# Gated graph recurrence, masked attention, graph convolutions and layer norms

A Trainium2 kernel in raw Bass, and a series of changes to it. Each change is traced through the code, then its result is given.

The kernel handles 32 graphs as 16 pairs. The front lane runs two recurrent steps of pair `p` while the back lane runs the third step, attention and two graph convolutions of pair `q = p - 1`. Most fp32 products are made of three float32r matmuls over a high and a low part: the tensor engine writes `ps0` and `ps1` of each lane (two PSUM banks each), scalar copies out the high part and vector subtracts to get the low part. Gpsimd computes the kept part of the state, the powers and the bias adds, and sync moves pairs in and out. Each engine but sync runs `body(0, None)`, then bodies with both lanes, then `body(None, LAST)`. Counting semaphores with thresholds computed from the pair or step index order the lanes' buffers across engines.

## The inputs

The reference program's inputs, by name, type and shape:

~~~text
x: float32 [32, 256, 256]
adj: float32 [256, 256]
L0_gnn_w3_w: float32 [256, 512]
L0_gnn_w3_b: float32 [256]
L0_gnn_u3_w: float32 [256, 256]
L0_gnn_u3_b: float32 [256]
L0_gnn_w4_w: float32 [256, 512]
L0_gnn_w4_b: float32 [256]
L0_gnn_w5_w: float32 [256, 512]
L0_gnn_w5_b: float32 [256]
L0_gnn_u5_w: float32 [256, 256]
L0_gnn_u5_b: float32 [256]
L1_gnn_Wq: float32 [256, 256]
L1_gnn_Wk: float32 [256, 256]
L1_gnn_Wv: float32 [256, 256]
L2_gnn_weight: float32 [256, 256]
L2_gnn_bias: float32 [256]
L3_gnn_weight: float32 [256, 256]
L3_gnn_bias: float32 [256]
~~~

## The kernel

This version passes the check below.

~~~python
from contextlib import ExitStack
from types import SimpleNamespace
import concourse.bass as bass
from concourse import mybir
P = 128
F32 = mybir.dt.float32
F32R = mybir.dt.float32r
ALU = mybir.AluOpType
ACT = mybir.ActivationFunctionType
AX = mybir.AxisListType
EPS = 1e-5
TINY = 1.1754944e-38
def build(nc, x, adj, w3_w, w3_b, u3_w, u3_b, w4_w, w4_b, w5_w, w5_b, u5_w, u5_b, wq, wk, wv,
          l2_w, l2_b, l3_w, l3_b, out):
    B, N, D = x.shape
    C = N // P
    G = 2
    T = G * N
    PAIRS = B // G
    assert N == D and C == 2 and T == 512
    LAST = PAIRS - 1
    x_pairs = x.rearrange("(q g) (c p) d -> q p g c d", g=G, p=P)
    out_pairs = out.rearrange("(q g) (c p) d -> q p g c d", g=G, p=P)
    with ExitStack() as ctx:
        def sb(name, shape, dt=F32):
            return ctx.enter_context(nc.sbuf_tensor(name, shape, dt))
        def sem(name):
            return ctx.enter_context(nc.semaphore(name))
        def split_matrix(name):
            return SimpleNamespace(hi=sb(name + "_hi", [P, C, D], F32R), lo=sb(name + "_lo", [P, C, D], F32R))
        adjT = split_matrix("adjT")
        norm_adjT = split_matrix("norm_adjT")
        w3T = split_matrix("w3T")
        w4T = split_matrix("w4T")
        w5T = split_matrix("w5T")
        u3T = split_matrix("u3T")
        u5T = split_matrix("u5T")
        wvT = split_matrix("wvT")
        wqk = split_matrix("wqk")
        w2s = split_matrix("w2s")
        w3s = split_matrix("w3s")
        ident = sb("ident", [P, P])
        adj_nat = sb("adj_nat", [P, C, N])
        ones = sb("ones", [P, 1])
        neg_half = sb("neg_half", [P, 2 * C])
        bias_in = sb("bias_in", [P, 5, C])
        bias_z = sb("bias_z", [P, C])
        bias_r = sb("bias_r", [P, C])
        bias_c = sb("bias_c", [P, C])
        bias_out = sb("bias_out", [P, 2, D])
        deg = sb("deg", [P, C])
        deg_floor = sb("deg_floor", [P, C])
        deg_pos = sb("deg_pos", [P, C])
        deg_pow = sb("deg_pow", [P, C])
        deg_inv = sb("deg_inv", [P, C])
        def make_state(n):
            return SimpleNamespace(
                feat=sb(f"{n}_feat", [P, C, T]), feat_hi=sb(f"{n}_feat_hi", [P, C, T], F32R),
                feat_lo=sb(f"{n}_feat_lo", [P, C, T], F32R), node_hi=sb(f"{n}_node_hi", [P, G, C, D], F32R),
                node_lo=sb(f"{n}_node_lo", [P, G, C, D], F32R),
                s_feat=sem(f"{n}_s_feat"), s_feat_hi=sem(f"{n}_s_feat_hi"), s_feat_lo=sem(f"{n}_s_feat_lo"),
                s_turned=sem(f"{n}_s_turned"), s_node_hi=sem(f"{n}_s_node_hi"), s_node_lo=sem(f"{n}_s_node_lo"))
        state_f, state_b = make_state("hf"), make_state("hb")
        def make_lane(n, state):
            lane = SimpleNamespace(
                state=state,
                ps0=ctx.enter_context(nc.psum_tensor(f"{n}_ps0", [P, 2, T], F32)),
                ps1=ctx.enter_context(nc.psum_tensor(f"{n}_ps1", [P, 2, T], F32)),
                a_hi=sb(f"{n}_a_hi", [P, C, T], F32R), a_lo=sb(f"{n}_a_lo", [P, C, T], F32R),
                gate=sb(f"{n}_gate", [P, C, T]),
                rh_hi=sb(f"{n}_rh_hi", [P, C, T], F32R), rh_lo=sb(f"{n}_rh_lo", [P, C, T], F32R),
                z=sb(f"{n}_z", [P, C, T]),
                kept=sb(f"{n}_kept", [P, C, T]),
                cand=sb(f"{n}_cand", [P, C, T]))
            for s in ("mixed", "a_hi", "a_lo", "base", "base_kept", "reset", "reset_arg", "r", "rh", "rh_hi",
                      "rh_lo", "update", "z", "zh", "kept", "cand", "tanh", "zc"):
                lane.__dict__["s_" + s] = sem(f"{n}_s_{s}")
            return lane
        front, back = make_lane("f", state_f), make_lane("b", state_b)
        def per_graph(t):
            return t[:].rearrange("p c (k n) -> p c k n", k=C)
        x_front = sb("x_front", [P, G, C, D])
        x_back = sb("x_back", [P, G, C, D])
        h3 = back.cand
        summed = sb("summed", [P, G, C, D])
        normed = sb("normed", [P, G, C, D])
        skip = sb("skip", [P, G, C, D])
        result = sb("result", [P, G, C, D])
        x_hi, x_lo = per_graph(back.a_hi), per_graph(back.a_lo)
        y_hi, y_lo = per_graph(back.rh_hi), per_graph(back.rh_lo)
        v_hi, v_lo = sb("v_hi", [P, G, C, D], F32R), sb("v_lo", [P, G, C, D], F32R)
        rel, rel_sq = per_graph(back.gate), per_graph(back.z)
        rel_hi, rel_lo = sb("rel_hi", [P, G, C, N], F32R), sb("rel_lo", [P, G, C, N], F32R)
        stats = sb("stats", [P, G, C, 6])
        moments = sb("moments", [P, G, C, 2])
        pad = sb("pad", [P, 1])
        var_eps = sb("var_eps", [P, G, C])
        rstd = sb("rstd", [P, G, C])
        norm_sq = sb("norm_sq", [P, G, C])
        norm_inv = sb("norm_inv", [P, G, C])
        w3_nat, w4_nat, w5_nat = back.gate[:], back.z[:], back.kept[:]
        flat = lambda t: t[:].rearrange("p g c d -> p (g c) d")
        u3_nat, u5_nat = flat(x_back)[:, 0:C], flat(x_back)[:, C:2 * C]
        wq_nat, wk_nat = flat(summed)[:, 0:C], flat(summed)[:, C:2 * C]
        wv_nat, w2_nat = flat(normed)[:, 0:C], flat(normed)[:, C:2 * C]
        w3s_nat = flat(skip)[:, 0:C]
        adj_rows, norm_full = flat(result)[:, 0:C], flat(result)[:, C:2 * C]
        s_x_front, s_x_back, s_stored = sem("s_x_front"), sem("s_x_back"), sem("s_stored")
        s_load = {n: sem("s_load_" + n) for n in ("adj", "u3", "w4", "w3", "w5", "u5", "qk", "v", "l23", "bias")}
        s_consts, s_bias, s_halves = sem("s_consts"), sem("s_bias"), sem("s_halves")
        s_deg, s_deg_pow, s_rows, s_norm_full = sem("s_deg"), sem("s_deg_pow"), sem("s_rows"), sem("s_norm_full")
        s_prep, s_prep_hi, s_prep_lo = sem("s_prep"), sem("s_prep_hi"), sem("s_prep_lo")
        s_in_turned = sem("s_in_turned")
        s_h3, s_h3_turned = sem("s_h3"), sem("s_h3_turned")
        s_sum, s_stats, s_moments, s_var, s_rstd, s_normed = (
            sem("s_sum"), sem("s_stats"), sem("s_moments"), sem("s_var"), sem("s_rstd"), sem("s_normed"))
        s_x1_turned, s_x1_hi, s_x1_lo = sem("s_x1_turned"), sem("s_x1_hi"), sem("s_x1_lo")
        s_y, s_y_hi, s_y_lo = sem("s_y"), sem("s_y_hi"), sem("s_y_lo")
        s_v, s_v_hi, s_v_lo = sem("s_v"), sem("s_v_hi"), sem("s_v_lo")
        s_rel, s_masked, s_rel_hi, s_rel_sq, s_rel_lo = (
            sem("s_rel"), sem("s_masked"), sem("s_rel_hi"), sem("s_rel_sq"), sem("s_rel_lo"))
        s_norm, s_norm_sq, s_norm_inv, s_attended = sem("s_norm"), sem("s_norm_sq"), sem("s_norm_inv"), sem("s_attended")
        s_x_hi, s_x_lo, s_skip = sem("s_x_hi"), sem("s_x_lo"), sem("s_skip")
        s_ax, s_ax_hi, s_ax_lo, s_conv = sem("s_ax"), sem("s_ax_hi"), sem("s_ax_lo"), sem("s_conv")
        def upto(n, k=1):
            return 2 * n + k + 1
        def ln(q, j, g):
            return 8 * q + 2 * j + g + 1
        def conv(q, j, g=1):
            return 4 * q + 2 * j + g + 1
        prepared = [adjT, u3T, w4T, w3T, w5T, u5T, wvT, wqk, norm_adjT]
        def prep_bank(i):
            ps = (back.ps0, back.ps1)[i // 2 % 2]
            return ps[:, i % 2, :].rearrange("p (c n) -> p c n", c=C)
        block = ctx.enter_context(nc.Block())
        @block.sync
        def _(sp):
            def rows(w):
                return w.rearrange("(c p) d -> p c d", p=P)
            sp.dma_start(adj_nat[:], rows(adj)).then_inc(s_load["adj"], 16)
            sp.dma_start(x_front[:], x_pairs[0]).then_inc(s_x_front, 16)
            sp.dma_start(u3_nat, rows(u3_w)).then_inc(s_load["u3"], 16)
            sp.dma_start(w4_nat, rows(w4_w)).then_inc(s_load["w4"], 16)
            sp.dma_start(w3_nat, rows(w3_w)).then_inc(s_load["w3"], 16)
            sp.dma_start(w5_nat, rows(w5_w)).then_inc(s_load["w5"], 16)
            sp.dma_start(u5_nat, rows(u5_w)).then_inc(s_load["u5"], 16)
            sp.dma_start(wv_nat, rows(wv)).then_inc(s_load["v"], 16)
            sp.dma_start(wq_nat, rows(wq)).then_inc(s_load["qk"], 16)
            sp.dma_start(wk_nat, rows(wk)).then_inc(s_load["qk"], 16)
            sp.dma_start(w2_nat, rows(l2_w)).then_inc(s_load["l23"], 16)
            sp.dma_start(w3s_nat, rows(l3_w)).then_inc(s_load["l23"], 16)
            def load_front(p):
                sp.wait_ge(s_in_turned, upto(p - 1))
                sp.wait_ge(state_f.s_node_lo, upto(2 * p - 2))
                sp.dma_start(x_front[:], x_pairs[p]).then_inc(s_x_front, 16)
            def load_back(q):
                sp.wait_ge(s_sum, ln(q - 1, 0, 1))
                sp.dma_start(x_back[:], x_pairs[q]).then_inc(s_x_back, 16)
            def store(q):
                sp.wait_ge(s_normed, ln(q, 3, 1))
                sp.dma_start(out_pairs[q], result[:]).then_inc(s_stored, 16)
            load_front(1)
            sp.wait_ge(s_prep, 6)
            sp.dma_start(x_back[:], x_pairs[0]).then_inc(s_x_back, 16)
            with sp.Fori(1, LAST) as p:
                load_front(p + 1)
                load_back(p)
                store(p - 1)
            load_back(LAST)
            store(LAST - 1)
            store(LAST)
            sp.wait_ge(s_stored, 16 * PAIRS)
        @block.gpsimd
        def _(pool):
            pool.memset(ident[:], 0.0).then_inc(s_consts, 1)
            pool.memset(ones[:], 1.0).then_inc(s_consts, 1)
            pool.memset(neg_half[:], -0.5).then_inc(s_consts, 1)
            pool.wait_ge(s_consts, 3)
            pool.affine_select(out=ident[:], in_=ident[:], compare_op=ALU.not_equal, fill=1.0, base=0,
                               pattern=[[-1, P]], channel_multiplier=1).then_inc(s_consts, 1)
            for i, b in enumerate((w3_b, u3_b, w4_b, w5_b, u5_b)):
                pool.dma_start(bias_in[:, i, :], b.rearrange("(c p) -> p c", p=P),
                               allow_slow_non_contiguous=True).then_inc(s_load["bias"], 16)
            for i, b in enumerate((l2_b, l3_b)):
                pool.dma_start(bias_out[:, i, :], b.partition_broadcast(P)).then_inc(s_load["bias"], 16)
            pool.wait_ge(s_deg, 3)
            pool.tensor_tensor(deg_pow[:], deg_floor[:], neg_half[:, 0:C], ALU.pow).then_inc(s_deg_pow, 1)
            def keep(L, n):
                S = L.state
                pool.wait_ge(S.s_feat, upto(n))
                for k in range(C):
                    pool.wait_ge(L.s_z, upto(n, k))
                    pool.tensor_tensor(L.kept[:, k], L.z[:, k], S.feat[:, k], ALU.mult).then_inc(L.s_zh, 1)
                for k in range(C):
                    pool.wait_ge(L.s_zh, upto(n, k))
                    pool.tensor_tensor(L.kept[:, k], S.feat[:, k], L.kept[:, k], ALU.subtract).then_inc(L.s_kept, 1)
            def inverse_std(q, j, g):
                pool.wait_ge(s_var, ln(q, j, g))
                pool.tensor_tensor(rstd[:, g], var_eps[:, g], neg_half[:, 0:C], ALU.pow).then_inc(s_rstd, 1)
            def inverse_norm(q):
                pool.wait_ge(s_norm_sq, q + 1)
                pool.tensor_tensor(norm_inv[:].rearrange("p g c -> p (g c)"), norm_sq[:].rearrange("p g c -> p (g c)"),
                                   neg_half[:], ALU.pow).then_inc(s_norm_inv, 1)
            def add_bias(q, j, g):
                pool.wait_ge(s_normed, ln(q, j + 1, g))
                for c in range(C):
                    ins = pool.tensor_tensor(skip[:, g, c], normed[:, g, c], bias_out[:, j], ALU.add)
                ins.then_inc(s_skip, 1)
            def body(p, q):
                if q is not None:
                    keep(back, q)
                if p is not None:
                    keep(front, 2 * p)
                if q is not None:
                    for g in range(G):
                        inverse_std(q, 0, g)
                    inverse_norm(q)
                    for g in range(G):
                        inverse_std(q, 1, g)
                    for g in range(G):
                        add_bias(q, 0, g)
                if p is not None:
                    keep(front, 2 * p + 1)
                if q is not None:
                    for g in range(G):
                        inverse_std(q, 2, g)
                    for g in range(G):
                        add_bias(q, 1, g)
                    for g in range(G):
                        inverse_std(q, 3, g)
            pool.wait_ge(s_load["bias"], 16 * 7)
            body(0, None)
            with pool.Fori(1, PAIRS) as p:
                body(p, p - 1)
            body(None, LAST)
        @block.tensor
        def _(pe):
            def product(bank, stationary, moving, start=True, stop=True):
                terms = [(s, m) for (sh, sl), (mh, ml) in zip(stationary, moving)
                         for s, m in ((sh, mh), (sh, ml), (sl, mh))]
                for i, (s, m) in enumerate(terms):
                    last = pe.matmul(bank, s, m, start=start and i == 0, stop=stop and i == len(terms) - 1,
                                     skip_group_check=True)
                return last
            def columns(m, k):
                return [(m.hi[:, c, k * P:(k + 1) * P], m.lo[:, c, k * P:(k + 1) * P]) for c in range(C)]
            def whole(m):
                return [(m.hi[:, c, :], m.lo[:, c, :]) for c in range(C)]
            def graph_columns(hi, lo, g, k):
                return [(hi[:, g, c, k * P:(k + 1) * P], lo[:, g, c, k * P:(k + 1) * P]) for c in range(C)]
            def graph_whole(hi, lo, g):
                return [(hi[:, g, c, :], lo[:, g, c, :]) for c in range(C)]
            def turn_matrix(i, src):
                bank = prep_bank(i)
                for k in range(C):
                    for c in range(C):
                        last = pe.transpose(bank[:, k, c * P:(c + 1) * P], src[:, c, k * P:(k + 1) * P], ident[:])
                last.then_inc(s_prep, 1)
            pe.wait_ge(s_consts, 4)
            pe.wait_ge(s_load["adj"], 16)
            turn_matrix(0, adj_nat)
            pe.wait_ge(s_load["u3"], 16)
            turn_matrix(1, u3_nat)
            pe.wait_ge(s_halves, 1)
            turn_matrix(2, w4_nat)
            pe.wait_ge(s_halves, 2)
            turn_matrix(3, w3_nat)
            pe.wait_ge(s_halves, 3)
            pe.wait_ge(s_prep_lo, 1)
            turn_matrix(4, w5_nat)
            pe.wait_ge(s_load["u5"], 16)
            pe.wait_ge(s_prep_lo, 2)
            turn_matrix(5, u5_nat)
            def prepare_back():
                pe.wait_ge(s_load["v"], 16)
                pe.wait_ge(s_prep_lo, 3)
                turn_matrix(6, wv_nat)
                pe.wait_ge(s_load["qk"], 32)
                pe.wait_ge(s_prep_lo, 4)
                bank = prep_bank(7)
                for k in range(C):
                    for c in range(C):
                        last = pe.matmul(bank[:, k, :], wq_nat[:, c, k * P:(k + 1) * P], wk_nat[:, c, :],
                                         start=c == 0, stop=c == C - 1)
                last.then_inc(s_prep, 1)
                pe.wait_ge(s_rows, 1)
                pe.wait_ge(s_prep_lo, 5)
                turn_matrix(8, adj_rows)
            def turn_input(p):
                pe.wait_ge(s_x_front, 16 * p + 16)
                pe.wait_ge(front.s_z, 4 * p)
                for k in range(C):
                    for g in range(G):
                        for c in range(C):
                            last = pe.transpose(front.ps0[:, k, g * N + c * P:g * N + (c + 1) * P],
                                                x_front[:, g, c, k * P:(k + 1) * P], ident[:])
                    last.then_inc(s_in_turned, 1)
            def mix(L, n, turned=0):
                S = L.state
                pe.wait_ge(S.s_node_lo, upto(n))
                pe.wait_ge(L.s_tanh, 2 * n)
                if L is back:
                    pe.wait_ge(s_ax_lo, 4 * n)
                else:
                    pe.wait_ge(state_b.s_node_lo, turned)
                for k in range(C):
                    for g in range(G):
                        last = product(L.ps1[:, k, g * N:(g + 1) * N],
                                       graph_columns(S.node_hi, S.node_lo, g, k), whole(adjT))
                    last.then_inc(L.s_mixed, 1)
            def base(L, n):
                S = L.state
                pe.wait_ge(S.s_feat_lo, upto(n))
                if L is back:
                    pe.wait_ge(s_sum, 8 * n)
                for k in range(C):
                    product(L.ps0[:, k], columns(u3T, k), [(S.feat_hi[:, c], S.feat_lo[:, c]) for c in range(C)],
                            ).then_inc(L.s_base, 1)
            def mixed(L):
                return [(L.a_hi[:, c], L.a_lo[:, c]) for c in range(C)]
            def reset(L, n):
                pe.wait_ge(L.s_a_lo, upto(n))
                for k in range(C):
                    product(L.ps1[:, k], columns(w4T, k), mixed(L)).then_inc(L.s_reset, 1)
            def update(L, n):
                for k in range(C):
                    pe.wait_ge(L.s_base_kept, upto(n, k))
                    product(L.ps0[:, k], columns(w3T, k), mixed(L), start=False).then_inc(L.s_update, 1)
            def candidate_mixed(L, n):
                for k in range(C):
                    pe.wait_ge(L.s_reset_arg, upto(n, k))
                    product(L.ps1[:, k], columns(w5T, k), mixed(L), stop=False)
            def candidate_reset(L, n):
                pe.wait_ge(L.s_rh_lo, upto(n))
                for k in range(C):
                    product(L.ps1[:, k], columns(u5T, k), [(L.rh_hi[:, c], L.rh_lo[:, c]) for c in range(C)],
                            start=False).then_inc(L.s_cand, 1)
            def turn(L, n, source, ready, count, done):
                pe.wait_ge(ready, count)
                for g in range(G):
                    for c in range(C):
                        for k in range(C):
                            last = pe.transpose(L.ps1[:, g, c * D + k * P:c * D + (k + 1) * P],
                                                source[:, k, g * N + c * P:g * N + (c + 1) * P], ident[:])
                    last.then_inc(done, 1)
            def turn_x1(q, g):
                pe.wait_ge(s_normed, ln(q, 0, g))
                for k in range(C):
                    for c in range(C):
                        last = pe.transpose(back.ps1[:, g, k * N + c * P:k * N + (c + 1) * P],
                                            normed[:, g, c, k * P:(k + 1) * P], ident[:])
                last.then_inc(s_x1_turned, 1)
            def keys(q, g):
                pe.wait_ge(s_x1_lo, upto(q, g))
                for k in range(C):
                    last = product(back.ps0[:, g, k * N:(k + 1) * N], columns(wqk, k), graph_whole(x_hi, x_lo, g))
                last.then_inc(s_y, 1)
            def values(q, g):
                for c in range(C):
                    last = product(back.ps1[:, g, c * D:(c + 1) * D], graph_columns(x_hi, x_lo, g, c), whole(wvT))
                last.then_inc(s_v, 1)
            def relate(q, g):
                pe.wait_ge(s_y_lo, upto(q, g))
                for c in range(C):
                    last = product(back.ps0[:, g, c * N:(c + 1) * N], graph_columns(x_hi, x_lo, g, c),
                                   graph_whole(y_hi, y_lo, g))
                last.then_inc(s_rel, 1)
            def sum_squares(q, g):
                pe.wait_ge(s_v_lo, upto(q, g))
                pe.wait_ge(s_rel_sq, upto(q, g))
                for c in range(C):
                    for m in range(C):
                        last = pe.matmul(back.ps1[:, g, c:c + 1], rel_sq[:, g, m, c * P:(c + 1) * P], ones[:],
                                         start=m == 0, stop=m == C - 1, skip_group_check=True)
                last.then_inc(s_norm, 1)
            def attend(q, g):
                pe.wait_ge(s_rel_lo, upto(q, g))
                for c in range(C):
                    last = product(back.ps0[:, g, c * D:(c + 1) * D], graph_columns(rel_hi, rel_lo, g, c),
                                   graph_whole(v_hi, v_lo, g))
                last.then_inc(s_attended, 1)
            def mix_nodes(q, j, g):
                pe.wait_ge(s_x_lo, conv(q, j, g))
                if j == 0:
                    pe.wait_ge(s_norm_sq, q + 1)
                for k in range(C):
                    last = product(back.ps1[:, g, k * N:(k + 1) * N], graph_columns(x_hi, x_lo, g, k),
                                   whole((adjT, norm_adjT)[j]))
                last.then_inc(s_ax, 1)
            def convolve(q, j, g):
                pe.wait_ge(s_ax_lo, conv(q, j, g))
                for c in range(C):
                    last = product(back.ps0[:, g, c * D:(c + 1) * D], graph_columns(y_hi, y_lo, g, c),
                                   whole((w2s, w3s)[j]))
                last.then_inc(s_conv, 1)
            def body(p, q):
                if p is not None:
                    turn_input(p)
                if q is not None:
                    mix(back, q)
                    base(back, q)
                    reset(back, q)
                if p is not None:
                    base(front, 2 * p)
                    mix(front, 2 * p, 2 * p)
                if q is not None:
                    update(back, q)
                    candidate_mixed(back, q)
                if p is not None:
                    reset(front, 2 * p)
                if q is not None:
                    candidate_reset(back, q)
                if p is not None:
                    update(front, 2 * p)
                    candidate_mixed(front, 2 * p)
                if q is not None:
                    turn(back, q, h3, s_h3, upto(q), s_h3_turned)
                if p is not None:
                    candidate_reset(front, 2 * p)
                if q is not None:
                    for g in range(G):
                        turn_x1(q, g)
                    for g in range(G):
                        keys(q, g)
                if p is not None:
                    turn(front, 2 * p, state_f.feat, state_f.s_feat, upto(2 * p + 1), state_f.s_turned)
                if q is not None:
                    for g in range(G):
                        values(q, g)
                if p is not None:
                    base(front, 2 * p + 1)
                if q is not None:
                    for g in range(G):
                        relate(q, g)
                if p is not None:
                    mix(front, 2 * p + 1, 2 * p)
                if q is not None:
                    for g in range(G):
                        sum_squares(q, g)
                    for g in range(G):
                        attend(q, g)
                if p is not None:
                    reset(front, 2 * p + 1)
                    update(front, 2 * p + 1)
                if q is not None:
                    for g in range(G):
                        mix_nodes(q, 0, g)
                if p is not None:
                    candidate_mixed(front, 2 * p + 1)
                if q is not None:
                    for g in range(G):
                        convolve(q, 0, g)
                if p is not None:
                    candidate_reset(front, 2 * p + 1)
                if q is not None:
                    for g in range(G):
                        mix_nodes(q, 1, g)
                if p is not None:
                    turn(front, 2 * p + 1, state_b.feat, state_b.s_feat, upto(p), state_b.s_turned)
                if q is not None:
                    for g in range(G):
                        convolve(q, 1, g)
            pe.wait_ge(s_prep_lo, 6)
            prepare_back()
            body(0, None)
            pe.wait_ge(s_prep_lo, len(prepared) + 2)
            with pe.Fori(1, PAIRS) as p:
                body(p, p - 1)
            body(None, LAST)
        @block.scalar
        def _(act):
            def copy(dst, src):
                return act.activation(dst, src, ACT.Copy)
            for i in range(8):
                act.wait_ge(s_prep, i + 1)
                copy(prepared[i].hi[:], prep_bank(i)).then_inc(s_prep_hi, 1)
            act.wait_ge(s_norm_full, 1)
            copy(norm_adjT.hi[:], norm_full).then_inc(s_prep_hi, 1)
            act.wait_ge(s_load["l23"], 32)
            copy(w2s.hi[:], w2_nat).then_inc(s_prep_hi, 1)
            copy(w3s.hi[:], w3s_nat).then_inc(s_prep_hi, 1)
            act.wait_ge(s_bias, 3)
            def input_hi(p):
                S = state_f
                act.wait_ge(s_x_front, 16 * p + 16)
                act.wait_ge(front.s_mixed, 4 * p)
                for g in range(G):
                    copy(S.node_hi[:, g], x_front[:, g]).then_inc(S.s_node_hi, 1)
                act.wait_ge(front.s_base, 4 * p)
                act.wait_ge(front.s_kept, 4 * p)
                act.wait_ge(front.s_rh, 4 * p)
                for k in range(C):
                    act.wait_ge(s_in_turned, upto(p, k))
                    copy(S.feat_hi[:, k], front.ps0[:, k]).then_inc(S.s_feat_hi, 1)
                    copy(S.feat[:, k], front.ps0[:, k]).then_inc(S.s_feat, 1)
            def a_hi(L, n):
                for k in range(C):
                    act.wait_ge(L.s_mixed, upto(n, k))
                    copy(L.a_hi[:, k], L.ps1[:, k]).then_inc(L.s_a_hi, 1)
            def keep_base(L, n):
                for k in range(C):
                    act.wait_ge(L.s_base, upto(n, k))
                    act.activation(L.gate[:, k], L.ps0[:, k], ACT.Identity,
                                   bias=bias_r[:, k:k + 1]).then_inc(L.s_base_kept, 1)
            def reset_gate(L, n):
                for k in range(C):
                    act.wait_ge(L.s_reset_arg, upto(n, k))
                    act.activation(L.gate[:, k], L.gate[:, k], ACT.Sigmoid).then_inc(L.s_r, 1)
            def rh_hi(L, n):
                for k in range(C):
                    act.wait_ge(L.s_rh, upto(n, k))
                    copy(L.rh_hi[:, k], L.gate[:, k]).then_inc(L.s_rh_hi, 1)
            def update_gate(L, n):
                for k in range(C):
                    act.wait_ge(L.s_update, upto(n, k))
                    act.activation(L.z[:, k], L.ps0[:, k], ACT.Sigmoid, bias=bias_z[:, k:k + 1]).then_inc(L.s_z, 1)
            def candidate(L, n):
                for k in range(C):
                    act.wait_ge(L.s_cand, upto(n, k))
                    act.activation(L.cand[:, k], L.ps1[:, k], ACT.Tanh, bias=bias_c[:, k:k + 1]).then_inc(L.s_tanh, 1)
            def feat_hi(S, v):
                for k in range(C):
                    act.wait_ge(S.s_feat, upto(v, k))
                    copy(S.feat_hi[:, k], S.feat[:, k]).then_inc(S.s_feat_hi, 1)
            def node_hi(S, v, turned):
                for g in range(G):
                    act.wait_ge(S.s_turned, turned + g + 1)
                    copy(S.node_hi[:, g], front.ps1[:, g].rearrange("p (c d) -> p c d", c=C)).then_inc(S.s_node_hi, 1)
            def graph_hi(dst, src, ready, count, g, done):
                act.wait_ge(ready, count)
                copy(dst[:, g].rearrange("p c n -> p (c n)"), src).then_inc(done, 1)
            def x1_hi(q, g):
                graph_hi(x_hi, back.ps1[:, g], s_x1_turned, upto(q, g), g, s_x1_hi)
            def keys_hi(q, g):
                graph_hi(y_hi, back.ps0[:, g], s_y, upto(q, g), g, s_y_hi)
            def values_hi(q, g):
                graph_hi(v_hi, back.ps1[:, g], s_v, upto(q, g), g, s_v_hi)
            def relation_hi(q, g):
                act.wait_ge(s_masked, upto(q, g))
                act.activation(rel_sq[:, g], rel[:, g], ACT.Square).then_inc(s_rel_sq, 1)
                copy(rel_hi[:, g], rel[:, g]).then_inc(s_rel_hi, 1)
            def conv_x_hi(q, j, g):
                act.wait_ge(s_normed, ln(q, j + 1, g))
                copy(x_hi[:, g], normed[:, g]).then_inc(s_x_hi, 1)
            def conv_ax_hi(q, j, g):
                graph_hi(y_hi, back.ps1[:, g], s_ax, conv(q, j, g), g, s_ax_hi)
            def body(p, q):
                if p is not None:
                    input_hi(p)
                if q is not None:
                    a_hi(back, q)
                    keep_base(back, q)
                    reset_gate(back, q)
                    rh_hi(back, q)
                if p is not None:
                    keep_base(front, 2 * p)
                    a_hi(front, 2 * p)
                if q is not None:
                    update_gate(back, q)
                if p is not None:
                    reset_gate(front, 2 * p)
                    rh_hi(front, 2 * p)
                if q is not None:
                    candidate(back, q)
                if p is not None:
                    update_gate(front, 2 * p)
                    candidate(front, 2 * p)
                    feat_hi(state_f, 2 * p + 1)
                if q is not None:
                    for g in range(G):
                        x1_hi(q, g)
                    for g in range(G):
                        keys_hi(q, g)
                if p is not None:
                    node_hi(state_f, 2 * p + 1, 2 * p)
                if q is not None:
                    for g in range(G):
                        values_hi(q, g)
                if p is not None:
                    keep_base(front, 2 * p + 1)
                if q is not None:
                    for g in range(G):
                        relation_hi(q, g)
                if p is not None:
                    a_hi(front, 2 * p + 1)
                    reset_gate(front, 2 * p + 1)
                    rh_hi(front, 2 * p + 1)
                    update_gate(front, 2 * p + 1)
                if q is not None:
                    for g in range(G):
                        conv_x_hi(q, 0, g)
                    for g in range(G):
                        conv_ax_hi(q, 0, g)
                if p is not None:
                    candidate(front, 2 * p + 1)
                    feat_hi(state_b, p)
                if q is not None:
                    for g in range(G):
                        conv_x_hi(q, 1, g)
                if p is not None:
                    node_hi(state_b, p, 2 * p)
                if q is not None:
                    for g in range(G):
                        conv_ax_hi(q, 1, g)
            body(0, None)
            with act.Fori(1, PAIRS) as p:
                body(p, p - 1)
            body(None, LAST)
        @block.vector
        def _(dve):
            def full(t):
                return t.bitcast(F32)
            def prep_lo(i, src):
                dve.wait_ge(s_prep_hi, i + 1)
                m = (prepared + [w2s, w3s])[i]
                dve.tensor_tensor(m.lo[:], src, full(m.hi[:]), ALU.subtract).then_inc(s_prep_lo, 1)
            prep_lo(0, prep_bank(0))
            for w, name in ((w4_nat, "w4"), (w3_nat, "w3"), (w5_nat, "w5")):
                dve.wait_ge(s_load[name], 16)
                dve.tensor_tensor(w[:, :, 0:D], w[:, :, 0:D], w[:, :, D:2 * D], ALU.add).then_inc(s_halves, 1)
            for i in range(1, 6):
                prep_lo(i, prep_bank(i))
            dve.wait_ge(s_load["bias"], 16 * 7)
            dve.tensor_tensor(bias_z[:], bias_in[:, 0], bias_in[:, 1], ALU.add).then_inc(s_bias, 1)
            dve.tensor_tensor(bias_r[:], bias_in[:, 2], bias_in[:, 1], ALU.add).then_inc(s_bias, 1)
            dve.tensor_tensor(bias_c[:], bias_in[:, 3], bias_in[:, 4], ALU.add).then_inc(s_bias, 1)
            dve.wait_ge(s_load["adj"], 16)
            dve.tensor_reduce(deg[:], adj_nat[:], AX.X, ALU.add).then_inc(s_deg, 1)
            dve.wait_ge(s_deg, 1)
            dve.tensor_scalar(deg_floor[:], deg[:], TINY, None, ALU.max).then_inc(s_deg, 1)
            dve.tensor_scalar(deg_pos[:], deg[:], 0.0, None, ALU.is_gt).then_inc(s_deg, 1)
            dve.wait_ge(s_deg, 3)
            dve.wait_ge(s_deg_pow, 1)
            dve.tensor_tensor(deg_inv[:], deg_pow[:], deg_pos[:], ALU.mult).then_inc(s_deg, 1)
            dve.wait_ge(s_deg, 4)
            for c in range(C):
                last = dve.tensor_scalar(adj_rows[:, c], adj_nat[:, c], deg_inv[:, c:c + 1], None, ALU.mult)
            last.then_inc(s_rows, 1)
            prep_lo(6, prep_bank(6))
            prep_lo(7, prep_bank(7))
            dve.wait_ge(s_prep, 9)
            for c in range(C):
                last = dve.tensor_scalar(norm_full[:, c], prep_bank(8)[:, c], deg_inv[:, c:c + 1], None, ALU.mult)
            last.then_inc(s_norm_full, 1)
            prep_lo(8, norm_full)
            prep_lo(9, w2_nat)
            prep_lo(10, w3s_nat)
            def input_lo(p):
                S = state_f
                for g in range(G):
                    dve.wait_ge(S.s_node_hi, upto(2 * p, g))
                    dve.tensor_tensor(S.node_lo[:, g], x_front[:, g], full(S.node_hi[:, g]),
                                      ALU.subtract).then_inc(S.s_node_lo, 1)
                for k in range(C):
                    dve.wait_ge(S.s_feat, upto(2 * p, k))
                    dve.tensor_tensor(S.feat_lo[:, k], front.ps0[:, k], full(S.feat_hi[:, k]),
                                      ALU.subtract).then_inc(S.s_feat_lo, 1)
            def a_lo(L, n):
                for k in range(C):
                    dve.wait_ge(L.s_a_hi, upto(n, k))
                    dve.tensor_tensor(L.a_lo[:, k], L.ps1[:, k], full(L.a_hi[:, k]),
                                      ALU.subtract).then_inc(L.s_a_lo, 1)
            def reset_arg(L, n):
                for k in range(C):
                    dve.wait_ge(L.s_base_kept, upto(n, k))
                    dve.wait_ge(L.s_reset, upto(n, k))
                    dve.tensor_tensor(L.gate[:, k], L.ps1[:, k], L.gate[:, k], ALU.add).then_inc(L.s_reset_arg, 1)
            def reset_h(L, n):
                S = L.state
                dve.wait_ge(S.s_feat, upto(n))
                for k in range(C):
                    dve.wait_ge(L.s_r, upto(n, k))
                    dve.tensor_tensor(L.gate[:, k], L.gate[:, k], S.feat[:, k], ALU.mult).then_inc(L.s_rh, 1)
                for k in range(C):
                    dve.wait_ge(L.s_rh_hi, upto(n, k))
                    dve.tensor_tensor(L.rh_lo[:, k], L.gate[:, k], full(L.rh_hi[:, k]),
                                      ALU.subtract).then_inc(L.s_rh_lo, 1)
            def new_h(L, n, dst, done):
                for k in range(C):
                    dve.wait_ge(L.s_tanh, upto(n, k))
                    dve.tensor_tensor(L.cand[:, k], L.z[:, k], L.cand[:, k], ALU.mult).then_inc(L.s_zc, 1)
                for k in range(C):
                    dve.wait_ge(L.s_kept, upto(n, k))
                    dve.wait_ge(L.s_zc, upto(n, k))
                    dve.tensor_tensor(dst[:, k], L.kept[:, k], L.cand[:, k], ALU.add).then_inc(done, 1)
            def feat_lo(S, v):
                for k in range(C):
                    dve.wait_ge(S.s_feat_hi, upto(v, k))
                    dve.tensor_tensor(S.feat_lo[:, k], S.feat[:, k], full(S.feat_hi[:, k]),
                                      ALU.subtract).then_inc(S.s_feat_lo, 1)
            def node_lo(S, v):
                for g in range(G):
                    dve.wait_ge(S.s_node_hi, upto(v, g))
                    dve.tensor_tensor(S.node_lo[:, g], front.ps1[:, g].rearrange("p (c d) -> p c d", c=C),
                                      full(S.node_hi[:, g]), ALU.subtract).then_inc(S.s_node_lo, 1)
            def moments_of(q, j, g):
                dve.wait_ge(s_sum, ln(q, j, g))
                for c in range(C):
                    last = dve.bn_stats(stats[:, g, c], summed[:, g, c])
                last.then_inc(s_stats, 1)
                dve.wait_ge(s_stats, ln(q, j, g))
                dve.memset(pad[:], 0.0)
                for c in range(C):
                    last = dve.bn_aggr(moments[:, g, c], stats[:, g, c])
                last.then_inc(s_moments, 1)
                dve.wait_ge(s_moments, ln(q, j, g))
                dve.tensor_scalar(var_eps[:, g], moments[:, g, :, 1], EPS, None, ALU.add).then_inc(s_var, 1)
            def normalise(q, j, g, dst):
                dve.wait_ge(s_rstd, ln(q, j, g))
                for c in range(C):
                    last = dve.tensor_scalar(dst[:, g, c], summed[:, g, c], moments[:, g, c, 0:1],
                                             rstd[:, g, c:c + 1], ALU.subtract, ALU.mult)
                last.then_inc(s_normed, 1)
            def graph_bank(ps, g):
                return ps[:, g].rearrange("p (c d) -> p c d", c=C)
            def sum_gnn(q, g):
                dve.wait_ge(s_x_back, 16 * q + 16)
                dve.wait_ge(s_h3_turned, upto(q, g))
                dve.tensor_tensor(summed[:, g], graph_bank(back.ps1, g), x_back[:, g], ALU.add).then_inc(s_sum, 1)
            def sum_attended(q, g):
                dve.wait_ge(s_norm_inv, q + 1)
                dve.wait_ge(s_attended, upto(q, g))
                for c in range(C):
                    last = dve.scalar_tensor_tensor(summed[:, g, c], back.ps0[:, g, c * D:(c + 1) * D],
                                                    norm_inv[:, g, c:c + 1], normed[:, g, c], ALU.mult, ALU.add)
                last.then_inc(s_sum, 1)
            def sum_conv(q, j, g):
                dve.wait_ge(s_skip, conv(q, j, g))
                dve.wait_ge(s_conv, conv(q, j, g))
                dve.tensor_tensor(summed[:, g], graph_bank(back.ps0, g), skip[:, g], ALU.add).then_inc(s_sum, 1)
            def graph_lo(lo, hi, src, ready, count, g, done):
                dve.wait_ge(ready, count)
                dve.tensor_tensor(lo[:, g], src, full(hi[:, g]), ALU.subtract).then_inc(done, 1)
            def x1_lo(q, g):
                graph_lo(x_lo, x_hi, graph_bank(back.ps1, g), s_x1_hi, upto(q, g), g, s_x1_lo)
            def keys_lo(q, g):
                graph_lo(y_lo, y_hi, graph_bank(back.ps0, g), s_y_hi, upto(q, g), g, s_y_lo)
            def values_lo(q, g):
                graph_lo(v_lo, v_hi, graph_bank(back.ps1, g), s_v_hi, upto(q, g), g, s_v_lo)
            def mask(q, g):
                dve.wait_ge(s_rel, upto(q, g))
                dve.tensor_tensor(rel[:, g], graph_bank(back.ps0, g), adj_nat[:], ALU.mult).then_inc(s_masked, 1)
            def relation_lo(q, g):
                graph_lo(rel_lo, rel_hi, rel[:, g], s_rel_hi, upto(q, g), g, s_rel_lo)
            def norms(q):
                dve.wait_ge(s_norm, upto(q))
                dve.tensor_copy(norm_sq[:], back.ps1[:, :, 0:C]).then_inc(s_norm_sq, 1)
            def conv_x_lo(q, j, g):
                graph_lo(x_lo, x_hi, normed[:, g], s_x_hi, conv(q, j, g), g, s_x_lo)
            def conv_ax_lo(q, j, g):
                graph_lo(y_lo, y_hi, graph_bank(back.ps1, g), s_ax_hi, conv(q, j, g), g, s_ax_lo)
            def body(p, q):
                if p is not None:
                    input_lo(p)
                if q is not None:
                    a_lo(back, q)
                    reset_arg(back, q)
                    reset_h(back, q)
                if p is not None:
                    a_lo(front, 2 * p)
                    reset_arg(front, 2 * p)
                    reset_h(front, 2 * p)
                if q is not None:
                    new_h(back, q, h3, s_h3)
                    for g in range(G):
                        sum_gnn(q, g)
                        moments_of(q, 0, g)
                    for g in range(G):
                        normalise(q, 0, g, normed)
                if p is not None:
                    new_h(front, 2 * p, state_f.feat, state_f.s_feat)
                if q is not None:
                    for g in range(G):
                        x1_lo(q, g)
                if p is not None:
                    feat_lo(state_f, 2 * p + 1)
                if q is not None:
                    for g in range(G):
                        keys_lo(q, g)
                if p is not None:
                    node_lo(state_f, 2 * p + 1)
                if q is not None:
                    for g in range(G):
                        values_lo(q, g)
                    for g in range(G):
                        mask(q, g)
                    for g in range(G):
                        relation_lo(q, g)
                if p is not None:
                    a_lo(front, 2 * p + 1)
                if q is not None:
                    norms(q)
                    for g in range(G):
                        sum_attended(q, g)
                        moments_of(q, 1, g)
                    for g in range(G):
                        normalise(q, 1, g, normed)
                if p is not None:
                    reset_arg(front, 2 * p + 1)
                    reset_h(front, 2 * p + 1)
                if q is not None:
                    for g in range(G):
                        conv_x_lo(q, 0, g)
                    for g in range(G):
                        conv_ax_lo(q, 0, g)
                    for g in range(G):
                        sum_conv(q, 0, g)
                        moments_of(q, 2, g)
                    for g in range(G):
                        normalise(q, 2, g, normed)
                if p is not None:
                    new_h(front, 2 * p + 1, state_b.feat, state_b.s_feat)
                    feat_lo(state_b, p)
                if q is not None:
                    for g in range(G):
                        conv_x_lo(q, 1, g)
                if p is not None:
                    node_lo(state_b, p)
                if q is not None:
                    for g in range(G):
                        conv_ax_lo(q, 1, g)
                    dve.wait_ge(s_stored, 16 * q)
                    for g in range(G):
                        sum_conv(q, 1, g)
                        moments_of(q, 3, g)
                    for g in range(G):
                        normalise(q, 3, g, result)
            body(0, None)
            with dve.Fori(1, PAIRS) as p:
                body(p, p - 1)
            body(None, LAST)
_INS = ["x", "adj", "L0_gnn_w3_w", "L0_gnn_w3_b", "L0_gnn_u3_w", "L0_gnn_u3_b", "L0_gnn_w4_w", "L0_gnn_w4_b",
        "L0_gnn_w5_w", "L0_gnn_w5_b", "L0_gnn_u5_w", "L0_gnn_u5_b", "L1_gnn_Wq", "L1_gnn_Wk", "L1_gnn_Wv",
        "L2_gnn_weight", "L2_gnn_bias", "L3_gnn_weight", "L3_gnn_bias"]
def kernel(**inputs):
    import numpy as _np
    import concourse.bacc as _bacc
    from concourse.bass_utils import run_bass_kernel_spmd as _run
    nc = _bacc.Bacc("TRN2", target_bir_lowering=False, num_devices=1)
    arrays, args = {}, []
    for name in _INS:
        a = _np.ascontiguousarray(inputs[name])
        arrays[f"in_{name}"] = a
        args.append(nc.dram_tensor(f"in_{name}", a.shape, mybir.dt.from_np(a.dtype), kind="ExternalInput").ap())
    shape = inputs["x"].shape
    args.append(nc.dram_tensor("out_0", shape, F32, kind="ExternalOutput").ap())
    build(nc, *args)
    r = _run(nc, [arrays], core_ids=[0])
    return r.results[0]["out_0"]
~~~

## The check

Each version is built for the chip and then run in the instruction-level simulator with its race detector on. The run must end, and the outputs must be finite and agree with the reference within bounds. A version can fail by a data race (a PSUM bank conflict among them), a semaphore race, a deadlock, NaN or inf, wrong values, a read of memory that it has not written, or a refusal by the build. The simulator fills memory that was never written with NaN and refuses most reads of bytes that still belong to an earlier tile.

## Change 1, to the kernel above

~~~diff
--- before.py
+++ after.py
@@ -132,6 +132,8 @@
         def prep_bank(i):
             ps = (back.ps0, back.ps1)[i // 2 % 2]
             return ps[:, i % 2, :].rearrange("p (c n) -> p c n", c=C)
+        def later(n):
+            return not (isinstance(n, int) and n == 0)
         block = ctx.enter_context(nc.Block())
         @block.sync
         def _(sp):
@@ -288,7 +290,7 @@
                 turn_matrix(8, adj_rows)
             def turn_input(p):
                 pe.wait_ge(s_x_front, 16 * p + 16)
-                pe.wait_ge(front.s_z, 4 * p)
+                pe.wait_ge(state_b.s_node_lo, upto(p - 1) if not isinstance(p, int) else 2 * p)
                 for k in range(C):
                     for g in range(G):
                         for c in range(C):
@@ -298,10 +300,11 @@
             def mix(L, n, turned=0):
                 S = L.state
                 pe.wait_ge(S.s_node_lo, upto(n))
-                pe.wait_ge(L.s_tanh, 2 * n)
-                if L is back:
+                if L is back and later(n):
                     pe.wait_ge(s_ax_lo, 4 * n)
-                else:
+                if L is front and later(n):
+                    pe.wait_ge(L.s_tanh, 2 * n)
+                if later(turned):
                     pe.wait_ge(state_b.s_node_lo, turned)
                 for k in range(C):
                     for g in range(G):
@@ -311,7 +314,7 @@
             def base(L, n):
                 S = L.state
                 pe.wait_ge(S.s_feat_lo, upto(n))
-                if L is back:
+                if L is back and later(n):
                     pe.wait_ge(s_sum, 8 * n)
                 for k in range(C):
                     product(L.ps0[:, k], columns(u3T, k), [(S.feat_hi[:, c], S.feat_lo[:, c]) for c in range(C)],
@@ -464,7 +467,8 @@
             prepare_back()
             body(0, None)
             pe.wait_ge(s_prep_lo, len(prepared) + 2)
-            with pe.Fori(1, PAIRS) as p:
+            body(1, 0)
+            with pe.Fori(2, PAIRS) as p:
                 body(p, p - 1)
             body(None, LAST)
         @block.scalar
@@ -483,12 +487,14 @@
             def input_hi(p):
                 S = state_f
                 act.wait_ge(s_x_front, 16 * p + 16)
-                act.wait_ge(front.s_mixed, 4 * p)
+                if later(p):
+                    act.wait_ge(front.s_mixed, 4 * p)
                 for g in range(G):
                     copy(S.node_hi[:, g], x_front[:, g]).then_inc(S.s_node_hi, 1)
-                act.wait_ge(front.s_base, 4 * p)
-                act.wait_ge(front.s_kept, 4 * p)
-                act.wait_ge(front.s_rh, 4 * p)
+                if later(p):
+                    act.wait_ge(front.s_base, 4 * p)
+                    act.wait_ge(front.s_kept, 4 * p)
+                    act.wait_ge(front.s_rh, 4 * p)
                 for k in range(C):
                     act.wait_ge(s_in_turned, upto(p, k))
                     copy(S.feat_hi[:, k], front.ps0[:, k]).then_inc(S.s_feat_hi, 1)
@@ -603,7 +609,8 @@
                     for g in range(G):
                         conv_ax_hi(q, 1, g)
             body(0, None)
-            with act.Fori(1, PAIRS) as p:
+            body(1, 0)
+            with act.Fori(2, PAIRS) as p:
                 body(p, p - 1)
             body(None, LAST)
         @block.vector
@@ -819,14 +826,16 @@
                 if q is not None:
                     for g in range(G):
                         conv_ax_lo(q, 1, g)
-                    dve.wait_ge(s_stored, 16 * q)
+                    if later(q):
+                        dve.wait_ge(s_stored, 16 * q)
                     for g in range(G):
                         sum_conv(q, 1, g)
                         moments_of(q, 3, g)
                     for g in range(G):
                         normalise(q, 3, g, result)
             body(0, None)
-            with dve.Fori(1, PAIRS) as p:
+            body(1, 0)
+            with dve.Fori(2, PAIRS) as p:
                 body(p, p - 1)
             body(None, LAST)
 _INS = ["x", "adj", "L0_gnn_w3_w", "L0_gnn_w3_b", "L0_gnn_u3_w", "L0_gnn_u3_b", "L0_gnn_w4_w", "L0_gnn_w4_b",
~~~

The change gives the tensor, scalar and vector engines an explicit `body(1, 0)` before their loops, skips several waits when the count is a literal zero, and alters the waits in `turn_input` and `mix`. Two things are to be checked: whether `state_b.s_node_lo` at `2 * p` follows every read of `front.ps0` that `turn_input` overwrites, and whether `s_ax_lo` without `s_tanh` covers every reader of `back.ps1` before `mix`.

`node_lo(state_b, p)` adds 2 to `state_b.s_node_lo` per pair, and both branches in `turn_input` evaluate to `2 * p`, the whole of pair p-1. That subtraction waits for `s_node_hi`, which waits for `s_turned`; the `turn` behind it waits for `state_b.s_feat`. `new_h` raises that only after `L.s_kept`, and `keep` raises `s_kept` only after front `s_z` has reached 4p. `update_gate` is the last reader of `front.ps0`. The earlier readers are covered by `s_feat_lo` in `base` and `s_base_kept` in `update`. So the overwrite follows every read.

`back.ps1` is written last in pair q-1 by `mix_nodes(q - 1, 1, g)`. `s_ax_lo` gains 4 per pair, so `4 * n` means the last `conv_ax_lo` is done, and `graph_lo` had waited there for `s_ax_hi`. The tanh read lies before `s_h3`, which `turn` awaits; `s_normed`, `s_x1_lo`, `s_v_lo` and `s_norm_sq` close the reads between. For n = 0 the preparation banks are closed by `s_prep_lo` at 11. The other skipped waits had threshold 0.

Verdict: it passes the check.

Result: the version passed the check.

## Change 2, to the kernel above

~~~diff
--- before.py
+++ after.py
@@ -301,8 +301,6 @@
                 pe.wait_ge(L.s_tanh, 2 * n)
                 if L is back:
                     pe.wait_ge(s_ax_lo, 4 * n)
-                else:
-                    pe.wait_ge(state_b.s_node_lo, turned)
                 for k in range(C):
                     for g in range(G):
                         last = product(L.ps1[:, k, g * N:(g + 1) * N],
@@ -336,6 +334,7 @@
                     product(L.ps1[:, k], columns(u5T, k), [(L.rh_hi[:, c], L.rh_lo[:, c]) for c in range(C)],
                             start=False).then_inc(L.s_cand, 1)
             def turn(L, n, source, ready, count, done):
+                pe.wait_ge(L.s_z, upto(n))
                 pe.wait_ge(ready, count)
                 for g in range(G):
                     for c in range(C):
~~~

The change removes the `state_b.s_node_lo` wait from the front lane's `mix` and adds a wait on `L.s_z` at the start of `turn`. Two things are to be checked: whether another wait orders `node_hi` and `node_lo` reads of `front.ps1` before `mix(front, 2 * p, 2 * p)` overwrites it, and whether `L.s_z` reaches `upto(n)` from work issued before each `turn`.

`node_hi(state_b, p, 2 * p)` and `node_lo(state_b, p)` read `front.ps1`, and the second, which waits for the first, adds 2 per pair to `state_b.s_node_lo`. In a tensor body with both lanes, `mix(back, q)` stands before `mix(front, 2 * p, 2 * p)` and waits for `state_b.s_node_lo` at `upto(q)`. With q = p-1 that is 2p, the count the removed line asked for. In `body(0, None)` the removed threshold was 0. The second front `mix` follows the `turn` into `state_f`, and its `S.s_node_lo` at 4p+4 closes those reads. `front.ps1` is free each time.

`update_gate` adds 2 to `L.s_z` per step, so `upto(n)` is the end of the update gate of step n. The matmuls behind it, `update(back, q)` and both front `update` calls, stand before the matching `turn` on the tensor queue. `turn` already waits for `new_h`, which needs `s_kept`, and `keep` raises that only after `s_z` reaches the same count. The added wait asks for nothing outside that chain, so it neither blocks nor reorders.

Verdict: it passes the check.

Result: the version passed the check.

## Change 3, on top of change 1

~~~diff
--- before.py
+++ after.py
@@ -232,7 +232,8 @@
                         inverse_std(q, 3, g)
             pool.wait_ge(s_load["bias"], 16 * 7)
             body(0, None)
-            with pool.Fori(1, PAIRS) as p:
+            body(1, 0)
+            with pool.Fori(2, PAIRS) as p:
                 body(p, p - 1)
             body(None, LAST)
         @block.tensor
@@ -290,7 +291,8 @@
                 turn_matrix(8, adj_rows)
             def turn_input(p):
                 pe.wait_ge(s_x_front, 16 * p + 16)
-                pe.wait_ge(state_b.s_node_lo, upto(p - 1) if not isinstance(p, int) else 2 * p)
+                if later(p):
+                    pe.wait_ge(front.s_z, 4 * p)
                 for k in range(C):
                     for g in range(G):
                         for c in range(C):
@@ -467,8 +469,7 @@
             prepare_back()
             body(0, None)
             pe.wait_ge(s_prep_lo, len(prepared) + 2)
-            body(1, 0)
-            with pe.Fori(2, PAIRS) as p:
+            with pe.Fori(1, PAIRS) as p:
                 body(p, p - 1)
             body(None, LAST)
         @block.scalar
~~~

The change peels `body(1, 0)` on gpsimd, rolls that iteration back into the tensor loop, and has `turn_input` wait on `front.s_z`. Two things are to be checked: whether the register-counted waits in `mix` and `base` give the right thresholds in the tensor loop's first iteration, and whether `front.s_z` at `4 * p` follows every read of `front.ps0` that `turn_input` overwrites.

In the loop `p` is a register value, so `later(n)` is true for the back lane and its waits are emitted on every trip. At p = 1, `mix(back, q)` asks `s_ax_lo` for 0 and `base(back, q)` asks `s_sum` for 0, which pass at once; `state_b.s_node_lo` must reach `upto(0)` = 2, raised by vector in `body(0, None)`. The banks of `back.ps0` and `back.ps1` are free by then, because `s_prep_lo` at 11 stands before the loop and covers all eleven preparation subtractions. `mix(front, 2 * p, 2 * p)` asks for `s_tanh` 4 and `state_b.s_node_lo` 2, exactly what pair 0 produces. Trip p asks for 4(p-1) and 8(p-1), the totals through back pair p-2.

`front.s_z` grows by 2 per step, so `4 * p` marks the sigmoid of step 2p-1, the last read of `front.ps0`. The input copies are closed by `s_feat_lo` in `base` and the bias copy by `s_base_kept` in `update`, both awaited earlier on the tensor queue. `turn_input` then writes banks without a pending reader.

Verdict: it passes the check.

Result: the version passed the check.
